# A change to a kernel

A Trainium2 kernel in raw Bass. Each change is traced through the code before it is run; then its result is given, and at the end why.

## The inputs

From the reference program:

~~~python
kernel_name = 'mk_xattn_ffn_d2_seqx_r8_6f5bc6'
~~~

The reference program's inputs, by name, type and shape:

~~~text
x: float32 [4, 256, 256]
ctx_2048: float32 [4, 512, 256]
mask_BxS2_ik0: int32 [4, 512]
L0_xattn_Wq: float32 [256, 256]
L0_xattn_bq: float32 [256]
L0_xattn_Wk: float32 [256, 256]
L0_xattn_bk: float32 [256]
L0_xattn_Wv: float32 [256, 256]
L0_xattn_bv: float32 [256]
L0_xattn_Wo: float32 [256, 256]
L0_xattn_bo: float32 [256]
L0_xattn_ln_gamma: float32 [256]
L0_xattn_ln_beta: float32 [256]
L0_xattn_residual_scale: float32 []
L0_ffn_w_router: float32 [8, 256]
L0_ffn_wg: float32 [8, 640, 256]
L0_ffn_wu: float32 [8, 640, 256]
L0_ffn_wd: float32 [8, 256, 640]
L0_ffn_sg: float32 [2, 640, 256]
L0_ffn_su: float32 [2, 640, 256]
L0_ffn_sd: float32 [2, 256, 640]
L1_xattn_Wq: float32 [256, 256]
L1_xattn_bq: float32 [256]
L1_xattn_Wkv: float32 [256, 512]
L1_xattn_bkv: float32 [512]
L1_xattn_Wp: float32 [256, 256]
L1_xattn_bp: float32 [256]
L1_ffn_Wr: float32 [256, 8]
L1_ffn_Wg: float32 [8, 256, 176]
L1_ffn_Wu: float32 [8, 256, 176]
L1_ffn_Wd: float32 [8, 176, 256]
L1_ffn_Sg: float32 [256, 704]
L1_ffn_Su: float32 [256, 704]
L1_ffn_Sd: float32 [704, 256]
L1_ffn_Wsg: float32 [256, 1]
~~~

## The kernel

This version passes the check below. Parts that the changes do not touch are left out, as marked.

~~~python
import math
from contextlib import ExitStack
import concourse.bass as bass
from concourse import mybir
F32 = mybir.dt.float32
F32R = mybir.dt.float32r
BF16 = mybir.dt.bfloat16
F16 = mybir.dt.float16
I32 = mybir.dt.int32
ALU = mybir.AluOpType
ACT = mybir.ActivationFunctionType
AX = mybir.AxisListType
P = 128
BATCH, SEQ, KEYS, D = 4, 256, 512, 256
H, HD = 16, 16
NT = BATCH * SEQ // P
NK = BATCH * KEYS // P
KT = KEYS // P
QT = SEQ // P
C = D // P
ROW = 32
# ... lines 22 to 25 left out
NE = 8
# ... lines 27 to 34 left out
        self.ring, self.ahead, self.before, self.after = ring, ahead, before, after
        self.reach, self.last = ring // steps, NE + before + after - 1
FFN0 = FeedForward("f0", width=128, steps=5, ring=5, ahead=2, before=1, after=1)
FFN1 = FeedForward("f1", width=128, steps=2, ring=6, ahead=3, before=2, after=1)
WEIGHTS = {}
# ... lines 40 to 45 left out
CUT = WEIGHTS["kv1"][0]
ROWS = {n: i * D for i, n in enumerate(("bv0", "bo0", "gamma", "beta", "bq1", "bk1", "bv1", "bp1"))}
def warm_up(pe, bank, lhs, rhs, matmuls=10):
    for _ in range(matmuls):
        pe.matmul(bank, lhs, rhs, start=True, stop=True)
# ... lines 51 to 54 left out
        self.eng, self.sh = eng, sh
# ... lines 56 to 62 left out
def setup_block(nc, sh, dram, sem):
    with ExitStack() as ctx:
# ... lines 65 to 76 left out
        with nc.Block() as block:
# ... lines 78 to 88 left out
            def _(act):
                act.dma_start(mask_i[:, :], dram["mask"]).then_inc(small_in, 16)
                act.dma_start(sh.rows[:, :], dram["rows"].to_broadcast([P, len(ROWS) * D])).then_inc(small_in, 16)
# ... lines 92 to 146 left out
def transpose_split_pe(pe, sh, turn, source, banks):
    for n in range(2 * C):
        half, c = n // C, n % C
        pe.wait_ge(sh.xn_ready, NT * turn + 4 * half + 4)
# ... lines 151 to 154 left out
def transpose_split_act(act, sh, turn, banks):
    for n in range(2 * C):
        half, c = n // C, n % C
        act.wait_ge(sh.turned, 2 * C * turn + n + 1)
        act.activation(sh.xt_hi[:, c, half * 512:(half + 1) * 512], banks[n][:, :], ACT.Copy).then_inc(sh.hi_ready, 1)
def transpose_split_dve(dve, sh, turn, banks):
    for n in range(2 * C):
        half, c = n // C, n % C
        cols = slice(half * 512, (half + 1) * 512)
        dve.wait_ge(sh.hi_ready, 2 * C * turn + n + 1)
# ... lines 165 to 167 left out
    last = None
# ... lines 169 to 174 left out
def weight(sh, name, c, lo=0, hi=None):
    at, cols = WEIGHTS[name]
    layer, at = (1, at - CUT) if at >= CUT else (0, at)
# ... lines 178 to 180 left out
def norm_dve(dve, step, sh, turn, source, stats, aggr, rstd):
# ... lines 182 to 184 left out
    dve.wait_ge(sh.std_ready, turn + 1)
    step(dve.reciprocal(rstd[:, :], rstd[:, :]))
def norm_act(act, sh, turn, rstd):
    act.wait_ge(sh.std_asked, turn + 1)
    act.activation(rstd[:, :], rstd[:, :], ACT.Sqrt).then_inc(sh.std_ready, 1)
def norm_block(nc, sh, sem, tag, router, experts, dram):
    with ExitStack() as ctx:
        def sb(name, shape, dt=F32):
            return ctx.enter_context(nc.sbuf_tensor(f"{name}_{tag}", shape, dt))
# ... lines 194 to 198 left out
        turn = 2 if router == "r0" else 5
# ... lines 200 to 208 left out
        sums = [sb(f"sums{i}", [P, 2 * NE]) for i in range(4)]
# ... lines 210 to 214 left out
        with nc.Block() as block:
# ... lines 216 to 222 left out
            def _(pe):
                transpose_split_pe(pe, sh, turn, xn, banks)
                pe.wait_ge(sh.hi_ready, 2 * C * (turn + 1))
                pe.wait_ge(sh.lo_ready, 2 * C * (turn + 1))
# ... lines 227 to 239 left out
            def _(act):
# ... lines 241 to 245 left out
                if router == "r1":
                    act.activation(gate[:, :], gate[:, :], ACT.Exp, scale=-1.0).then_inc(answered, 1)
# ... lines 248 to 322 left out
def attention0_block(nc, sh, dram, sem):
    W = QT * P
# ... lines 325 to 329 left out
    with ExitStack() as ctx:
        def sb(name, shape, dt=F32):
            return ctx.enter_context(nc.sbuf_tensor(name, shape, dt))
# ... lines 333 to 342 left out
        proj = [ctx.enter_context(nc.psum_tensor(f"proj{i}", [P, 512], F32)) for i in range(2)]
        score = [ctx.enter_context(nc.psum_tensor(f"score0_{i}", [P, 4, W], F32)) for i in range(2)]
# ... lines 345 to 349 left out
        score_done, clip_done, exp_done, pv_done = sem("score_done"), sem("clip_done"), sem("exp_done"), sem("pv_done")
        zeroed, probs_set, init, outs_done, recip_done = sem("zeroed0"), sem("probs_set"), sem("init0"), sem("outs_done"), sem("recip_done")
        v_done, v_free, turn_done, turn_free = sem("v_done"), sem("v_free"), sem("turn_done0"), sem("turn_free")
        with nc.Block() as block:
            @block.sync
            def _(sp):
                sp.dma_start(ctx_raw[:, :, :], dram["ctx"][0]).then_inc(ctx_in, 16)
                def to_slots(n, half, turn):
                    if turn is not None:
                        sp.wait_ge(slots_in[half], 16 * COPIES * turn)
                    for k, (name, parts) in enumerate((("flat_q", flat_q), ("flat_k", flat_k))):
                        sp.wait_ge(proj_lo, 2 * n + k + 1)
                        for part in range(2):
                            sp.dma_start(flat_parts[name][half, part], parts[part][:, :].bitcast(F32)).then_inc(flat_out[k], 16)
# ... lines 364 to 366 left out
                    for slot in range(SLOTS):
                        for i in range(2):
                            rows = slice(slot * ROW + i * HD, slot * ROW + (i + 1) * HD)
# ... lines 370 to 372 left out
                    for slot in range(SLOTS):
                        rows = slice(slot * ROW, (slot + 1) * ROW)
                        sp.dma_start(keys[half][rows, :, :].bitcast(F32), flat_parts["flat_k"][half, slot % 2].rearrange(
                            "(k r) n -> r k n", r=ROW)).then_inc(slots_in[half], 16)
# ... lines 377 to 391 left out
            def _(pool):
# ... lines 393 to 397 left out
                with pool.Fori(0, BATCH) as b:
                    pool.wait_ge(clip_done, 4 * QUADS * b + 2)
                    pool.sem_inc(clip_turn, 1)
                    pool.tensor_copy(exp_max_now[:, :], sh.exp_max[:, bass.ds(b * KT, KT), 0]).then_inc(max_set, 1)
                    pool.wait_ge(max_set, b + 1)
                    for g in range(QUADS):
                        group = QUADS * b + g
                        for i in range(KT):
                            pool.wait_ge(exp_done, 4 * group + i + 3)
# ... lines 407 to 411 left out
            def _(pe):
                def fill(name, half, tokens):
                    if name == "q0":
                        bank, rhs = proj[0][:, 0:W], lambda c: (sh.xt_hi[:, c, tokens], sh.xt_lo[:, c, tokens])
                    else:
                        bank, rhs = proj[1][:, :], lambda c: (ctx_hi[:, c, :], ctx_lo[:, c, :])
                    three_pass(pe, bank, lambda c: weight(sh, name, c, half * P, (half + 1) * P), rhs,
                               start=True, stop=True).then_inc(proj_done, 1)
                def fill_values(half):
                    for kt in range(KT):
                        rows = slice(kt * P, (kt + 1) * P)
# ... lines 423 to 427 left out
                def scores(quad, i):
                    half, at = quad // 2, quad % 2 * 4
# ... lines 430 to 433 left out
                def weigh(group, quad, i):
                    pe.wait_ge(clip_done, 4 * group + i + 3)
                    for h in range(4):
                        last = pe.matmul(out[quad % 2][h * ROW:(h + 1) * ROW, 0:W],
                                         values[quad // 2][:, i, quad % 2 * 4 + h, :],
                                         probs[i][:, h, :], start=i == 0, stop=i == KT - 1, skip_group_check=True)
                    last.then_inc(pv_done, 1)
# ... lines 441 to 459 left out
                with pe.Fori(0, BATCH) as b:
                    for g in range(QUADS):
                        group, n = QUADS * b + g, 2 * b + g // 2 + 2
                        batch = (b + 1) % BATCH
                        for i in range(3):
                            pe.wait_ge(exp_done, 4 * group + i + 2)
# ... lines 466 to 483 left out
                        pe.wait_ge(exp_done, 4 * group + 5)
# ... lines 485 to 497 left out
            def _(act):
# ... lines 499 to 505 left out
                def copy_outputs(group, par):
                    act.wait_ge(pv_done, 4 * group + 8)
                    act.wait_ge(turn_done, group + 2)
                    act.activation(outs[:, :], out[par][:, 0:W], ACT.Copy).then_inc(outs_done, 1)
                high(0, 0)
                high(1, 1)
                with act.Fori(0, BATCH) as b:
                    for g in range(QUADS):
                        group, par = QUADS * b + g, g % 2
                        for i in range(KT):
# ... lines 516 to 521 left out
                            act.activation(probs[i][:, :, :], score[i % 2][:, :, :], ACT.Exp,
                                           scale=HD ** -0.5).then_inc(exp_done, 1)
# ... lines 524 to 526 left out
            def _(dve):
# ... lines 528 to 533 left out
                def take_values(half, count):
                    dve.wait_ge(v_done, count)
                    at = ROWS["bv0"] + half * P
                    bias = sh.rows[:, at:at + P].rearrange("p (h d) -> p h d", h=H // 2)
                    dve.tensor_tensor(
                        values[half][:, :, :, 0:HD],
                        proj[0][:, :].rearrange("p (k h d) -> p k h d", k=KT, h=H // 2),
                        bias.unsqueeze(1).to_broadcast([P, KT, H // 2, HD]), ALU.add).then_inc(v_free, 1)
# ... lines 542 to 565 left out
                dve.sem_inc(exp_done, 2)
# ... lines 567 to 586 left out
def project_block(nc, sh, sem, tag, name):
    with ExitStack() as ctx:
        def sb(n, shape, dt=F32):
            return ctx.enter_context(nc.sbuf_tensor(f"{n}_{tag}", shape, dt))
# ... lines 591 to 593 left out
        outs = [ctx.enter_context(nc.psum_tensor(f"o_bank{n}_{tag}", [P, 512], F32)) for n in range(4)]
        turn = 1 if name == "o0" else 4
        out_done, beta_added = sem(f"out_done_{tag}"), sem(f"beta_added_{tag}")
        blank, blank_set, rows_blank = sb("blank", [P, 2 * D]), sem(f"blank_set_{tag}"), sem(f"rows_blank_{tag}")
        with nc.Block() as block:
# ... lines 599 to 607 left out
            def _(pe):
                transpose_split_pe(pe, sh, turn, sh.heads, banks)
                for t in range(NT):
                    if t % 4 == 0:
                        pe.wait_ge(sh.hi_ready, 2 * C * turn + C * (t // 4 + 1))
                        pe.wait_ge(sh.lo_ready, 2 * C * turn + C * (t // 4 + 1))
# ... lines 614 to 627 left out
            def _(dve):
# ... lines 629 to 635 left out
                def take(t):
                    dve.wait_ge(out_done, t // 2 + 1)
                    got = outs[t // 2][:, (t % 2) * D:(t % 2 + 1) * D]
# ... lines 639 to 658 left out
class Experts:
    def __init__(self, nc, ctx, sem, ffn):
        w, S, tag = ffn.width, ffn.ring, ffn.name
        def sb(n, shape, dt=F32):
            return ctx.enter_context(nc.sbuf_tensor(f"{n}_{tag}", shape, dt))
# ... lines 664 to 672 left out
        self.place = sb("place", [P, 2, NT], I32)
# ... lines 674 to 693 left out
def experts_block(nc, sh, dram, sem, own):
    ffn = own.ffn
    w, K, S, L, tag = ffn.width, ffn.steps, ffn.ring, ffn.ahead, ffn.name
    HALF = NT * P // 2
    TH = NT // 2
    G = 3
# ... lines 700 to 707 left out
    with ExitStack() as ctx:
        def sb(n, shape, dt=F32):
            return ctx.enter_context(nc.sbuf_tensor(f"{n}_{tag}", shape, dt))
# ... lines 711 to 739 left out
        def nth(step, it=0):
            return it * (GK // S) + (KA + step) // S
        with nc.Block() as block:
# ... lines 743 to 785 left out
            def _(pool):
# ... lines 787 to 793 left out
                for t in range(NT):
                    for i in range(2):
                        pool.indirect_dma_start(
                            back[i][:, t, :], None, all_out,
                            bass.IndirectOffsetOnAxis(ap=own.place[:, i, t:t + 1], axis=0)).then_inc(fetched[t // TH], 16)
# ... lines 799 to 801 left out
            def _(pe):
# ... lines 803 to 829 left out
                def rows_down(l, s):
                    bank, k = row_y[l // K % G], l % K
# ... lines 832 to 883 left out
            def _(act):
                def high(step, s, count, freed):
                    act.wait_ge(raw_in[s], count)
                    act.wait_ge(down_done, freed)
                    act.activation(hi[s][:, :], raw[s][:, :], ACT.Copy).then_inc(w_hi_done, 1)
                def rows_high(i, tile):
                    act.wait_ge(rows_turned, tile + 1)
                    act.activation(rows_hi[i % G][:, :, :].rearrange("p c n -> p (c n)"), turn_bank[:, :],
                                   ACT.Copy).then_inc(rows_hi_done, 1)
                def read_y(i, stored):
                    act.wait_ge(rows_stored[i % G], stored)
                    act.activation(rows_out[i % G][:, :, :].rearrange("p s d -> p (s d)"), row_y[i % G][:, :],
                                   ACT.Copy).then_inc(y_read, 1)
# ... lines 897 to 904 left out
                with act.Fori(0, TILES // G) as it:
                    for l in range(GK):
# ... lines 907 to 912 left out
                        act.activation(third(hid_hi, l), third(hid, l), ACT.Copy).then_inc(hi_done, 1)
# ... lines 914 to 930 left out
            def _(dve):
# ... lines 932 to 944 left out
                def hidden(u, tick, freed):
# ... lines 946 to 949 left out
                    if freed:
                        dve.wait_ge(down_done, freed)
# ... lines 952 to 955 left out
                def add(half, done):
                    dve.wait_ge(down_done, done)
                    for t in range(half * TH, (half + 1) * TH):
                        dve.scalar_tensor_tensor(
                            out=sh.x[:, t, :], in0=y[t // 2][:, (t % 2) * D:(t % 2 + 1) * D],
                            scalar=own.gate[:, t:t + 1], in1=sh.x[:, t, :], op0=ALU.mult,
                            op1=ALU.add).then_inc(added, 1)
                def mix(half, done):
                    tiles = range(half * TH, (half + 1) * TH)
                    dve.wait_ge(fetched[half], 32 * TH)
                    for i in range(2):
# ... lines 967 to 970 left out
                        dve.wait_ge(mixed, done + (i + 1) * len(tiles))
# ... lines 972 to 1006 left out
def keys1_block(nc, sh, dram, sem):
    with ExitStack() as ctx:
        def sb(n, shape, dt=F32):
            return ctx.enter_context(nc.sbuf_tensor(f"{n}_k1", shape, dt))
# ... lines 1011 to 1021 left out
        turn = [ctx.enter_context(nc.psum_tensor(f"turn{i}_k1", [P, 8 * P], BF16)) for i in range(2)]
# ... lines 1023 to 1031 left out
        STEPS = 14
        with nc.Block() as block:
# ... lines 1034 to 1039 left out
            def _(pool):
                pool.sem_inc(ctx_split, 1)
                with pool.Fori(0, BATCH + 1) as b:
                    pool.wait_ge(ctx_in, 16 * b + 16)
                    pool.wait_ge(kv_done, KT * b + 1)
# ... lines 1045 to 1054 left out
            def _(pe):
                pe.sem_inc(kv_done, 1)
                pe.sem_inc(turned, 1)
                def project(batch):
                    pe.wait_ge(ctx_split, batch + 2)
                    for kt in range(KT):
                        rows = slice(kt * P, (kt + 1) * P)
                        pe.wait_ge(kv_read, batch * KT + kt + 1)
# ... lines 1063 to 1067 left out
                with pe.Fori(0, BATCH) as b:
# ... lines 1069 to 1071 left out
                    for n in range(2 * TB):
                        pe.wait_ge(stacked, b * 2 * TB + n + 1)
                        for j in range(2 * KT):
                            hp, kt = 2 * (n % TB) + j // KT, j % KT
                            at = kt * H + 2 * hp
# ... lines 1077 to 1081 left out
            def _(act):
# ... lines 1083 to 1085 left out
                with act.Fori(0, BATCH) as b:
                    act.wait_ge(ints_ready, b + 1)
                    act.wait_ge(turned, b * 2 * TB + 1)
                    act.activation(stage_int[:, :, 0:3, :], scaled[:, :, :].unsqueeze(2).to_broadcast([P, KH, 3, HD]),
                                   ACT.Copy).then_inc(ints_staged, 1)
                    for n in range(2 * TB):
                        act.wait_ge(turned, b * 2 * TB + n + 2)
                        pair = 2 * (n % TB)
                        act.activation((sh.k_stack, sh.ki_stack)[n // TB][:, pair:pair + 2, bass.ds(b * KEYS, KEYS)],
                                       turn[n % 2][:, :].rearrange("p (h k) -> p h k", h=2),
                                       ACT.Copy).then_inc(stacked, 1)
            @block.vector
            def _(dve):
# ... lines 1099 to 1110 left out
                dve.sem_inc(kv_read, KT)
                with dve.Fori(0, BATCH) as b:
                    n = 0
                    def step(ins):
# ... lines 1115 to 1117 left out
                        dve.wait_ge(dve_step, b * STEPS + n)
                    for kt in range(KT):
                        dve.wait_ge(kv_done, b * KT + kt + 2)
                        dve.tensor_tensor(keys[:, kt * H:(kt + 1) * H, :].rearrange("p h d -> p (h d)"),
                                          kv[kt][:, 0:D], sh.rows[:, ROWS["bk1"]:ROWS["bk1"] + D], ALU.add)
                        dve.tensor_tensor(values[:, b * KT + kt, :], kv[kt][:, D:2 * D],
                                          sh.rows[:, ROWS["bv1"]:ROWS["bv1"] + D], ALU.add).then_inc(kv_read, 1)
                    dve.wait_ge(kv_read, KT + (b + 1) * KT)
                    dve.wait_ge(ints_staged, b + 1)
                    step(dve.tensor_reduce(scale[:, :], keys[:, :, :], AX.X, ALU.max, apply_absolute_value=True))
# ... lines 1128 to 1132 left out
                    dve.tensor_copy(sh.k_scale[:, bass.ds(b * KT, KT), :], scale[:, :].rearrange("p (k h) -> p k h", k=KT))
# ... lines 1134 to 1145 left out
                    assert n == STEPS
                    dve.sem_inc(stage_done, 1)
                vstep = Chain(dve, sh)
                dve.tensor_reduce(v_most[:, :], values[:, :, :].rearrange("p k j -> p j k"), AX.X, ALU.max,
# ... lines 1150 to 1157 left out
def queries1_block(nc, sh, sem):
    with ExitStack() as ctx:
        def sb(n, shape, dt=F32):
            return ctx.enter_context(nc.sbuf_tensor(f"{n}_q1", shape, dt))
        TH = NT * H
        queries = sh.heads[:, :, :].rearrange("p t (h d) -> p (t h) d", h=H)
        inverse = sb("inverse", [P, TH])
        stage = sb("stage", [P, TH, 4, HD], BF16)
        bank = [ctx.enter_context(nc.psum_tensor(f"q_bank{i}", [P, 512], F32)) for i in range(4)]
        turn = [ctx.enter_context(nc.psum_tensor(f"turn{i}_q1", [P, 8 * P], BF16)) for i in range(2)]
        q_done, staged, turned, stacked = sem("q_done"), sem("staged_q1"), sem("turned_q1"), sem("stacked_q1")
        with nc.Block() as block:
            @block.tensor
            def _(pe):
                for t in range(NT):
                    cols = slice(t * P, (t + 1) * P)
                    last = three_pass(pe, bank[t // 2][:, (t % 2) * D:(t % 2 + 1) * D],
# ... lines 1175 to 1178 left out
                for n in range(TH // 16):
# ... lines 1180 to 1182 left out
                    for j in range(8):
                        pair = 8 * n + j
                        last = pe.transpose(turn[n % 2][:, j * P:(j + 1) * P],
# ... lines 1186 to 1189 left out
            def _(act):
                for n in range(TH // 16):
                    act.wait_ge(turned, n + 1)
                    act.activation(sh.q_stack[:, 8 * n:8 * n + 8, :],
                                   turn[n % 2][:, :].rearrange("p (h k) -> p h k", h=8),
                                   ACT.Copy).then_inc(stacked, 1)
            @block.vector
            def _(dve):
                step = Chain(dve, sh)
                def take(t):
                    dve.wait_ge(q_done, t // 2 + 1)
                    return dve.scalar_tensor_tensor(
                        out=sh.heads[:, t, :], in0=bank[t // 2][:, (t % 2) * D:(t % 2 + 1) * D], scalar=HD ** -0.5,
                        in1=sh.bq1_scaled[:, :], op0=ALU.mult, op1=ALU.add)
                step.each((dve.memset(stage[:, :, 3, :], 0.0), dve.memset(sh.q_stage[:, :, 3, :], 0.0)))
                for half in range(2):
# ... lines 1206 to 1208 left out
                    step(dve.tensor_reduce(scale, queries[:, own, :], AX.X, ALU.max, apply_absolute_value=True))
# ... lines 1210 to 1213 left out
                    step.each(dve.tensor_scalar(stage[:, own, part, :], queries[:, own, :], MAGIC, -MAGIC,
                                                ALU.add, ALU.add) for part in range(3))
                    dve.sem_inc(staged, 1)
                    now, parts = queries[:, own, :], sh.q_stage[:, own, :, :]
                    step(dve.tensor_scalar(now, now, MAGIC, -MAGIC, ALU.add, ALU.add))
                    step(dve.tensor_tensor(now, now, scale.unsqueeze(2).to_broadcast([P, TH // 2, HD]), ALU.mult))
                    step(dve.tensor_copy(parts[:, :, 0, :], now))
                    step(dve.tensor_tensor(now, now, parts[:, :, 0, :], ALU.subtract))
                    step(dve.tensor_copy(parts[:, :, 1, :], now))
                    step(dve.tensor_tensor(parts[:, :, 2, :], now, parts[:, :, 1, :], ALU.subtract))
                step(dve.tensor_scalar(sh.q_scale_neg[:, :, 0], sh.q_scale[:, :, 0], -1.0, None, ALU.mult))
def attention1_block(nc, sh, sem):
    PAIRS, HALF = H // 2, NT // 2
    GROUPS = 2 * PAIRS
    CHUNKS = NK
    UNITS = HALF * NK * P // 512
# ... lines 1230 to 1242 stand in the diff
        v_sums = sb("v_sums", [P, 2, 2, H, HD], F16)
        v_pairs = exps[EXPS - 1][:, :, :].bitcast(F16).rearrange("p a (m i h d) -> p (a m) i h d", m=2, i=2, h=H)
# ... lines 1245 to 1325 stand in the diff
                def weigh(first):
                    group, c = first // CHUNKS, first % CHUNKS
                    pe.wait_ge(round_done, first + 2)
                    for shifted in (True, False) if c % 8 == 6 else (True,):
                        for i in range(2):
                            for h in range(2):
# ... lines 1332 to 1338 stand in the diff
                    last.then_inc(pv_done, 1)
                for n in range(UNITS):
                    look_scores(n, (1, 0))
                for n in range(UNITS, AHEAD):
                    if n == UNITS:
# ... lines 1344 to 1368 stand in the diff
                    p, half = pair_half(group)
                    rows = slice(half * HALF, (half + 1) * HALF)
                    stage = sh.q_stage[:, :, :, :].rearrange("p (t h) a d -> p t h a d", h=H)[
                        :, rows, 2 * p:2 * p + 2, 3, 0:9].rearrange("p t h (a b) -> p t h b a", b=3)
                    scale = sh.q_scale_neg[:, :, 0].rearrange("p (t h) -> p t h", h=H)[:, rows, 2 * p:2 * p + 2]
                    def over(tile):
                        return tile[:, :, :].unsqueeze(3).to_broadcast([P, HALF, 2, 3])
                    pool.wait_ge(top_done, group + 1)
                    pool.tensor_tensor(shift[:, :, :], top[:, :, :], scale, ALU.mult).then_inc(shift_set, 1)
                    pool.wait_ge(shift_set, 6 * group + 1)
                    pool.tensor_scalar(shift[:, :, :], shift[:, :, :], 1.0, LN255, ALU.mult, ALU.add).then_inc(shift_set, 1)
                    pool.wait_ge(shift_set, 6 * group + 2)
                    pool.tensor_copy(stage[:, :, :, 0, :], over(shift)).then_inc(shift_set, 1)
                    pool.wait_ge(shift_set, 6 * group + 3)
                    pool.tensor_tensor(rest[:, :, :], shift[:, :, :], stage[:, :, :, 0, 0], ALU.subtract).then_inc(shift_set, 1)
                    pool.wait_ge(shift_set, 6 * group + 4)
# ... lines 1385 to 1389 left out
                def scale_heads(group):
                    p, half = pair_half(group)
                    pool.wait_ge(heads_done, group + 1)
                    own = sh.heads[:, half * HALF:(half + 1) * HALF, p * 2 * HD:(p + 1) * 2 * HD]
                    pool.tensor_tensor(own, own, sh.v_scale[:, p * 2 * HD:(p + 1) * 2 * HD].unsqueeze(1).to_broadcast(
                        [P, HALF, 2 * HD]), ALU.mult).then_inc(scaled, 1)
                pool.memset(sum_col[:, :], 0.0).then_inc(init, 1)
                pool.tensor_tensor(fold[:, :], sh.ident[:, 0:2 * ROW], sh.ident[:, 2 * ROW:4 * ROW], ALU.add).then_inc(init, 1)
                pool.memset(back[:, :], -SHIFT).then_inc(init, 1)
                pool.wait_ge(init, 3)
                pool.memset(sum_col[:, HD:HD + 1], 1.0).then_inc(init, 1)
                v_four = sh.v_int[:, :, :, 0:HD].rearrange("p (m s i) h d -> p m s i h d", s=2, i=2)
                for i in range(2):
                    pool.tensor_tensor(v_pairs[:, :, i, :, :], v_four[:, :, 0, i, :, :], v_four[:, :, 1, i, :, :],
                                       ALU.subtract).then_inc(init, 1)
                pool.wait_ge(init, 6)
                v_two = v_pairs.rearrange("p (q m) i h d -> p q m i h d", m=2)
                for q in range(2):
                    pool.tensor_tensor(v_sums[:, q, :, :, :], v_two[:, q, 0, :, :, :], v_two[:, q, 1, :, :, :],
                                       ALU.add).then_inc(init, 1)
                pool.wait_ge(init, 8)
                set_shift(0)
                for step in range(STEPS):
                    pool.wait_ge(exp_done, 2 * step + 2)
                    if step >= ROUNDED:
                        pool.wait_ge(pv_done, (step - ROUNDED) // 2 + 1)
                    pool.tensor_scalar(rounded[step % ROUNDED][:, :, :], exps[step % EXPS][:, :, :], 1.0,
# ... lines 1417 to 1423 stand in the diff
            @block.scalar
            def _(act):
                act.wait_ge(init, 8)
                for step in range(STEPS + TAKE_AT + 1):
                    group, c = step // CHUNKS, step % CHUNKS
                    if step < STEPS:
                        if step >= EXPS:
                            act.wait_ge(sums_done, 2 * ((step - EXPS) // 2) + 2)
# ... lines 1432 to 1451 stand in the diff
                        dve.wait_ge(look_read, at + 1)
                        if group:
# ... lines 1454 to 1468 stand in the diff
                    own = sh.heads[:, half * HALF:(half + 1) * HALF, p * 2 * HD:(p + 1) * 2 * HD].rearrange(
                        "p t (h d) -> p t h d", h=2)
                    dve.tensor_tensor(own, got[:, :, :, 0:HD], recip[:, :, :].unsqueeze(3).to_broadcast(
                        [P, HALF, 2, HD]), ALU.mult).then_inc(look_read, 1)
                    dve.wait_ge(look_read, at + 1)
                    dve.sem_inc(heads_done, 1)
                for n in range(AHEAD):
                    if n == UNITS:
                        take_queries(0)
                    reduce(n)
                for step in range(STEPS):
                    if step + AHEAD < GROUPS * UNITS:
# ... lines 1481 to 1487 stand in the diff
def store_block(nc, sh, out, sem):
    stored = sem("stored")
    with nc.Block() as block:
        @block.sync
        def _(sp):
            sp.dma_start(out, sh.x[:, :, :]).then_inc(stored, 16)
            sp.wait_ge(stored, 16)
def build_program(nc, dram, out):
    with ExitStack() as ctx:
        def sb(name, shape, dt=F32):
            return ctx.enter_context(nc.sbuf_tensor(name, shape, dt))
        def sem(name):
            return ctx.enter_context(nc.semaphore(name))
        sh = Shared()
        sh.dve_step, sh.dve_steps = sem("dve_step"), 0
        sh.std_asked, sh.std_ready, sh.xn_ready, sh.turned, sh.hi_ready, sh.lo_ready = (
            sem(n) for n in ("std_asked", "std_ready", "xn_ready", "xn_turned", "hi_ready", "lo_ready"))
        sh.x, sh.heads = sb("x", [P, NT, D]), sb("heads", [P, NT, D])
        w1_hi, w1_lo = sb("w1_hi", [P, WCOLS - CUT], F32R), sb("w1_lo", [P, WCOLS - CUT], F32R)
        sh.xt_hi, sh.xt_lo = sb("xt_hi", [P, C, NT * P], F32R), sb("xt_lo", [P, C, NT * P], F32R)
        sh.rows, sh.rs, sh.rs_bo = sb("rows", [P, len(ROWS) * D]), sb("rs", [P, 1]), sb("rs_bo", [P, D])
        sh.bq1_scaled = sb("bq1_scaled", [P, D])
        sh.bias_q0, sh.bias_k0 = sb("bias_q0", [P, C]), sb("bias_k0", [P, C])
        sh.exp_max, sh.exp_min = sb("exp_max", [P, NK, 1]), sb("exp_min", [P, 1])
        sh.ident, sh.ident_bf, sh.ident_half = sb("ident", [P, P]), sb("ident_bf", [P, P], BF16), sb("ident_half", [P, P], F16)
        sh.priority = sb("priority", [P, NE])
        sh.before_me, sh.all_ones = sb("before_me", [P, P], BF16), sb("all_ones", [P, P], BF16)
        sh.tile_no = sb("tile_no", [P, TILES])
        sh.rows_in = nc.dram_tensor("expert_rows_in", (TILES + 3, TILE // P, P, D), F32, kind="Internal").ap()
        sh.rows_out = nc.dram_tensor("expert_rows_out", (TILES + 1, TILE // P, P, D), F32, kind="Internal").ap()
        with ExitStack() as first:
            w0_hi = first.enter_context(nc.sbuf_tensor("w0_hi", [P, CUT], F32R))
            w0_lo = first.enter_context(nc.sbuf_tensor("w0_lo", [P, CUT], F32R))
# ... lines 1521 to 1524 left out
            experts = Experts(nc, first, sem, FFN0)
            norm_block(nc, sh, sem, "n1", "r0", experts, dram)
            experts_block(nc, sh, dram, sem, experts)
        with ExitStack() as second:
            def sb2(name, shape, dt=F32):
                return second.enter_context(nc.sbuf_tensor(name, shape, dt))
            sh.k_stack, sh.ki_stack = (sb2(n, [P, H // 2, NK * P], BF16) for n in ("k_stack", "ki_stack"))
            sh.v_int, sh.v_scale = sb2("v_int", [P, NK, H, ROW], F16), sb2("v_scale", [P, D])
            sh.k_scale = sb2("k_scale", [P, NK, H])
            keys1_block(nc, sh, dram, sem)
            sh.q_stack = sb2("q_stack", [P, NT * H // 2, P], BF16)
# ... lines 1536 to 1554 left out
def _layout(np, a):
# ... lines 1556 to 1566 left out
    T["rows"] = np.concatenate([a["L0_xattn_bv"], a["L0_xattn_bo"], a["L0_xattn_ln_gamma"], a["L0_xattn_ln_beta"],
# ... lines 1568 to 1576 left out
    slots.append(_slots(np, a["L1_ffn_Sg"], a["L1_ffn_Su"], a["L1_ffn_Sd"], FFN1.width))
# ... lines 1578 to 1594 left out
~~~

## The check

Each version is built for the chip and then run in the instruction-level simulator with its race detector on. The run must end, and the outputs must be finite and agree with the reference within bounds. A version can fail by a data race, a semaphore race, a deadlock, NaN or inf, wrong values, a read of memory that it has not written, or a refusal by the build. The simulator fills memory that was never written with NaN and refuses most reads of bytes that still belong to an earlier tile.

## Change 1, to the kernel above

~~~diff
--- before.py
+++ after.py
@@ -1230,13 +1230,14 @@
     STEPS = GROUPS * CHUNKS
     AHEAD = CHUNKS + 5
     QW = HALF * P
-    EXPS, ROUNDED = 4, 4
-    TURN_AT, OUT_AT, TAKE_AT = 14, 6, 3
+    EXPS, ROUNDED, SCORES = 4, 6, 3
+    TURN_AT, OUT_AT, TAKE_AT = 14, 6, 1
     with ExitStack() as ctx:
         def sb(n, shape, dt=F32):
             return ctx.enter_context(nc.sbuf_tensor(f"{n}_a1", shape, dt))
         exps = [sb(f"exps{i}", [P, 2, QW]) for i in range(EXPS)]
-        rounded = [sb(f"rounded{i}", [P, 2, QW], F16) for i in range(ROUNDED)]
+        rounded = [sb(f"rounded{i}", [P, 2, QW], F16) for i in range(ROUNDED - 2)]
+        rounded += [sh.rows[:, i * QW:(i + 1) * QW].bitcast(F16).rearrange("p (h q) -> p h q", h=2) for i in range(2)]
         q_now = [sb(f"q_now{i}", [P, QW], BF16) for i in range(2)]
         most = [sb(f"most{i}", [P, HALF, 2, UNITS // HALF]) for i in range(2)]
         top, shift, rest = (sb(n, [P, HALF, 2]) for n in ("top", "shift", "rest"))
@@ -1245,81 +1246,86 @@
         taken, recip, back = sb("taken", [P, QW]), sb("recip", [P, HALF, 2]), sb("back", [P, QW], F16)
         sum_col, fold = sb("sum_col", [P, ROW]), sb("fold", [P, 2 * ROW])
         look = [ctx.enter_context(nc.psum_tensor(f"look{i}", [P, 2, 512], F32)) for i in range(2)]
-        score = [ctx.enter_context(nc.psum_tensor(f"score1_{i}", [P, 512], F32)) for i in range(2)]
-        out = [ctx.enter_context(nc.psum_tensor(f"out1_{i}", [P, 512], F32)) for i in range(2)]
+        score = [ctx.enter_context(nc.psum_tensor(f"score1_{i}", [P, 512], F32)) for i in range(SCORES)]
+        out = ctx.enter_context(nc.psum_tensor("out1", [P, 512], F32))
         look_done, look_read, top_done, shift_set = (sem(f"{n}_a1") for n in ("look_done", "look_read", "top_done", "shift_set"))
         score_done, exp_done, round_done = sem("score_done_a1"), sem("exp_done_a1"), sem("round_done")
         sums_done, pv_done, out_taken, heads_done, scaled = (
             sem(f"{n}_a1") for n in ("sums_done", "pv_done", "out_taken", "heads_done", "scaled"))
         init, recip_done = sem("init_a1"), sem("recip_done_a1")
-        def looks_before(step):
-            if step < 0:
-                return 0
-            return (min(step + AHEAD, GROUPS * UNITS) + 1 + min((step + CHUNKS - 1 - TURN_AT) // CHUNKS, GROUPS - 1)
-                    + max((step + CHUNKS - 1 - OUT_AT) // CHUNKS - 1, 0))
-        def turn_place(group):
-            if group == 0:
-                return UNITS
-            step = CHUNKS * (group - 1) + TURN_AT
-            return looks_before(step) + (step + AHEAD < GROUPS * UNITS)
-        def out_place(group):
-            step = CHUNKS * (group + 1) + OUT_AT
-            return looks_before(step) + (step + AHEAD < GROUPS * UNITS)
-        def look_place(n):
-            return n + (n >= UNITS) if n < AHEAD else looks_before(n - AHEAD)
+        fills = [("look", n) for n in range(UNITS)] + [("turn", 0)] + [("look", n) for n in range(UNITS, AHEAD)]
+        same_bank = set()
+        for step in range(STEPS):
+            group, c = step // CHUNKS, step % CHUNKS
+            if step + AHEAD < GROUPS * UNITS:
+                if c == OUT_AT + 1 and group:
+                    same_bank.add(len(fills))
+                fills.append(("look", step + AHEAD))
+            if c == TURN_AT and group + 1 < GROUPS:
+                fills.append(("turn", group + 1))
+            if c == OUT_AT + 1 and group:
+                fills.append(("out", group - 1))
+        fills.append(("out", GROUPS - 1))
+        place, bank_of, freed, last_in, now = {}, {}, {}, {}, 1
+        for at, fill in enumerate(fills):
+            now = now if at in same_bank else 1 - now
+            place[fill], bank_of[fill], freed[fill] = at, now, last_in.get(now, -1) + 1
+            last_in[now] = at
         def pair_half(group):
             return group % PAIRS, group // PAIRS
         with nc.Block() as block:
             @block.tensor
             def _(pe):
                 def look_scores(n, heads):
-                    (p, half), at = pair_half(n // UNITS), look_place(n)
+                    (p, half), fill = pair_half(n // UNITS), ("look", n)
                     t, kc = half * HALF + n % UNITS // KT, n % KT
-                    if at >= 2:
-                        pe.wait_ge(look_read, at - 1)
+                    if freed[fill]:
+                        pe.wait_ge(look_read, freed[fill])
                     for h in heads:
                         rows = slice(64 * h, 64 * h + 64)
-                        last = pe.matmul(look[at % 2][:, h, :], sh.q_stack[rows, t * PAIRS + p, :],
+                        last = pe.matmul(look[bank_of[fill]][:, h, :], sh.q_stack[rows, t * PAIRS + p, :],
                                          sh.k_stack[rows, p, kc * 512:(kc + 1) * 512], start=True, stop=True)
-                    if heads[-1] == 0:
+                    if len(heads) == 2 or heads[0] == 0:
                         last.then_inc(look_done, 1)
                 def turn_queries(group):
-                    (p, half), at = pair_half(group), turn_place(group)
-                    pe.wait_ge(look_read, at - 1)
+                    (p, half), fill = pair_half(group), ("turn", group)
+                    pe.wait_ge(look_read, freed[fill])
                     pe.wait_ge(shift_set, 6 * group + 6)
-                    bank = look[at % 2][:, 0, 0:QW // 2].bitcast(BF16)
+                    bank = look[bank_of[fill]][:, 0, 0:QW // 2].bitcast(BF16)
                     for t in range(HALF):
                         row = (half * HALF + t) * H + 2 * p
                         last = pe.transpose(bank[:, t * P:(t + 1) * P],
                                             sh.q_stage[:, row:row + 2, :, :].rearrange("p h a d -> p (h a d)"),
                                             sh.ident_bf[:, :])
                     last.then_inc(look_done, 1)
-                def fold_out(group):
-                    at = out_place(group)
-                    pe.wait_ge(look_read, at - 1)
-                    pe.wait_ge(out_taken, group + 1)
-                    for t in range(HALF):
-                        last = pe.matmul(look[at % 2][:, 0, t * 2 * ROW:(t + 1) * 2 * ROW], taken[:, t * P:(t + 1) * P],
+                def fold_out(group, tiles):
+                    fill = ("out", group)
+                    if tiles[0] == 0:
+                        pe.wait_ge(look_read, freed[fill])
+                        pe.wait_ge(out_taken, group + 1)
+                    for t in tiles:
+                        last = pe.matmul(look[bank_of[fill]][:, 0, t * 2 * ROW:(t + 1) * 2 * ROW], taken[:, t * P:(t + 1) * P],
                                          fold[:, :], start=t == 0, stop=True, skip_group_check=True)
-                    last.then_inc(look_done, 1)
+                    if tiles[-1] == HALF - 1:
+                        last.then_inc(look_done, 1)
                 def scores(step, h):
-                    group, c = step // CHUNKS, step % CHUNKS
-                    if step:
-                        pe.wait_ge(exp_done, 2 * step - 1 + h)
+                    group, c, n = step // CHUNKS, step % CHUNKS, 2 * step + h
+                    if n >= SCORES:
+                        pe.wait_ge(exp_done, n - SCORES + 1)
                     if c == 0 and h == 0:
-                        pe.wait_ge(look_read, turn_place(group) + 1)
+                        pe.wait_ge(look_read, place["turn", group] + 1)
                     rows = slice(64 * h, 64 * h + 64)
-                    pe.matmul(score[h][:, :], sh.ki_stack[rows, group % PAIRS, c * P:(c + 1) * P],
+                    pe.matmul(score[n % SCORES][:, :], sh.ki_stack[rows, group % PAIRS, c * P:(c + 1) * P],
                               q_now[group % 2][rows, :], start=True, stop=True).then_inc(score_done, 1)
                 def sums(first, part):
                     group = first // CHUNKS
                     pe.wait_ge(exp_done, 2 * first + 4)
-                    if first % CHUNKS == 0 and part == 0 and group >= 2:
-                        pe.wait_ge(out_taken, group - 1)
+                    if first % CHUNKS == 0 and part == 0 and group:
+                        pe.wait_ge(out_taken, group)
                     for i in range(2):
                         for h in range(2):
                             rows = slice((2 * i + h) * ROW, (2 * i + h + 1) * ROW)
-                            last = pe.matmul(out[group % 2][rows, part * 256:(part + 1) * 256], sum_col[:, :],
+                            last = pe.matmul(out[rows, part * 256:(part + 1) * 256], sum_col[:, :],
                                              exps[(first + i) % EXPS][:, h, part * 256:(part + 1) * 256],
                                              start=first % CHUNKS == 0 and part == 0, stop=False, skip_group_check=True)
                     last.then_inc(sums_done, 1)
@@ -1332,7 +1338,7 @@
                                 rows, head = slice((2 * i + h) * ROW, (2 * i + h + 1) * ROW), 2 * (group % PAIRS) + h
                                 if not shifted:
                                     rows = slice(rows.start, rows.start + HD)
-                                last = pe.matmul(out[group % 2][rows, :],
+                                last = pe.matmul(out[rows, :],
                                                  sh.v_int[:, c + i, head, :] if shifted else v_sums[:, c // 8, i, head, :],
                                                  rounded[(first + i) % ROUNDED][:, h, :] if shifted else back[:, :],
                                                  start=False, stop=c == CHUNKS - 2 and not shifted, skip_group_check=True)
@@ -1344,25 +1350,31 @@
                         turn_queries(0)
                     look_scores(n, (1, 0))
                 pe.wait_ge(init, 8)
-                for step in range(STEPS + 3):
+                for step in range(STEPS + 4):
+                    group, c = step // CHUNKS, step % CHUNKS
                     ahead = step + AHEAD < GROUPS * UNITS
-                    if ahead:
-                        look_scores(step + AHEAD, (1,))
                     if step < STEPS:
                         scores(step, 0)
                     if ahead:
-                        look_scores(step + AHEAD, (0,))
+                        look_scores(step + AHEAD, (1, 0))
                     if step < STEPS:
                         scores(step, 1)
-                    if 2 <= step < STEPS + 2:
+                    if 2 <= step < STEPS + 2 and (c not in (2, 3) or group in (0, GROUPS)):
                         sums((step - 2) // 2 * 2, (step - 2) % 2)
-                    if step >= 3 and step % 2 == 1:
+                    elif c == 3 and step < STEPS:
+                        sums(step - 3, 0)
+                        sums(step - 3, 1)
+                    if c == 1 and group:
                         weigh(step - 3)
-                    if step % CHUNKS == TURN_AT and step // CHUNKS + 1 < GROUPS:
-                        turn_queries(step // CHUNKS + 1)
-                    if step % CHUNKS == OUT_AT and step > CHUNKS:
-                        fold_out(step // CHUNKS - 1)
-                fold_out(GROUPS - 1)
+                    if c % 2 == 0 and c != 2 and 4 <= step <= STEPS:
+                        weigh(step - 4)
+                    if c == TURN_AT and group + 1 < GROUPS:
+                        turn_queries(group + 1)
+                    if c == OUT_AT and 0 < group < GROUPS:
+                        fold_out(group - 1, (0, 1))
+                    if c == OUT_AT + 1 and 0 < group < GROUPS:
+                        fold_out(group - 1, (2, 3))
+                fold_out(GROUPS - 1, range(HALF))
             @block.gpsimd
             def _(pool):
                 def set_shift(group):
@@ -1417,7 +1429,7 @@
                                        -SHIFT if step // 2 % 2 else SHIFT, ALU.mult, ALU.add).then_inc(round_done, 1)
                     if step % CHUNKS == TURN_AT - 3 and step // CHUNKS + 1 < GROUPS:
                         set_shift(step // CHUNKS + 1)
-                    if step % CHUNKS == OUT_AT + 3 and step > CHUNKS:
+                    if step % CHUNKS == OUT_AT + 4 and step > CHUNKS:
                         scale_heads(step // CHUNKS - 1)
                 scale_heads(GROUPS - 1)
                 pool.wait_ge(scaled, GROUPS)
@@ -1432,20 +1444,20 @@
                             act.wait_ge(round_done, step - EXPS + 1)
                         for h in range(2):
                             act.wait_ge(score_done, 2 * step + h + 1)
-                            act.activation(exps[step % EXPS][:, h, :], score[h][:, :], ACT.Exp,
+                            act.activation(exps[step % EXPS][:, h, :], score[(2 * step + h) % SCORES][:, :], ACT.Exp,
                                            scale=sh.k_scale[:, c, 2 * (group % PAIRS) + h:2 * (group % PAIRS) + h + 1]
                                            ).then_inc(exp_done, 1)
                     if c == TAKE_AT and group >= 1:
                         act.wait_ge(pv_done, group * CHUNKS // 2)
                         if group >= 2:
-                            act.wait_ge(look_done, out_place(group - 2) + 1)
-                        act.activation(taken[:, :], out[(group - 1) % 2][:, :], ACT.Copy).then_inc(out_taken, 1)
+                            act.wait_ge(look_done, place["out", group - 2] + 1)
+                        act.activation(taken[:, :], out[:, :], ACT.Copy).then_inc(out_taken, 1)
             @block.vector
             def _(dve):
                 def reduce(n):
-                    at = look_place(n)
+                    at = place["look", n]
                     dve.wait_ge(look_done, at + 1)
-                    dve.tensor_reduce(most[n // UNITS % 2][:, n % UNITS // KT, :, n % KT], look[at % 2][:, :, :], AX.X,
+                    dve.tensor_reduce(most[n // UNITS % 2][:, n % UNITS // KT, :, n % KT], look[bank_of["look", n]][:, :, :], AX.X,
                                       ALU.max).then_inc(look_read, 1)
                     if n % UNITS == UNITS - 1:
                         group = n // UNITS
@@ -1454,15 +1466,15 @@
                             dve.wait_ge(shift_set, 6 * group)
                         dve.tensor_reduce(top[:, :, :], most[group % 2][:, :, :, :], AX.X, ALU.max).then_inc(top_done, 1)
                 def take_queries(group):
-                    at = turn_place(group)
+                    at = place["turn", group]
                     dve.wait_ge(look_done, at + 1)
                     if group >= 2:
                         dve.wait_ge(score_done, 2 * CHUNKS * (group - 1))
                     dve.tensor_copy(q_now[group % 2][:, :],
-                                    look[at % 2][:, 0, 0:QW // 2].bitcast(BF16)).then_inc(look_read, 1)
+                                    look[bank_of["turn", group]][:, 0, 0:QW // 2].bitcast(BF16)).then_inc(look_read, 1)
                 def finish(group):
-                    (p, half), at = pair_half(group), out_place(group)
-                    got = look[at % 2][:, 0, 0:2 * ROW * HALF].rearrange("p (t h d) -> p t h d", t=HALF, h=2)
+                    (p, half), at = pair_half(group), place["out", group]
+                    got = look[bank_of["out", group]][:, 0, 0:2 * ROW * HALF].rearrange("p (t h d) -> p t h d", t=HALF, h=2)
                     dve.wait_ge(look_done, at + 1)
                     dve.reciprocal(recip[:, :, :], got[:, :, :, HD]).then_inc(recip_done, 1)
                     dve.wait_ge(recip_done, group + 1)
@@ -1481,7 +1493,7 @@
                         reduce(step + AHEAD)
                     if step % CHUNKS == TURN_AT and step // CHUNKS + 1 < GROUPS:
                         take_queries(step // CHUNKS + 1)
-                    if step % CHUNKS == OUT_AT and step > CHUNKS:
+                    if step % CHUNKS == OUT_AT + 1 and step > CHUNKS:
                         finish(step // CHUNKS - 1)
                 finish(GROUPS - 1)
                 dve.wait_ge(scaled, GROUPS)
~~~

### Trace

1. Hunks, in order.
   - Constants: `ROUNDED` goes 4 to 6, `SCORES = 3`, `TAKE_AT` goes 3 to 1. Two `rounded` buffers become fp16 views of `sh.rows`.
   - PSUM: three `score` banks and a single `out`. The closed-form place functions become a `fills` list with `place`, `bank_of`, `freed`.
   - PE: new look/turn/fold waits and banks, fold split in two parts, scores on ring `n % SCORES`, `sums` waiting `out_taken >= group`, `weigh` on the single `out`, and a rewritten step loop.
   - Pool: `scale_heads` at c = 10. ACT: ring of three, take at c = 1. DVE: looked-up places and banks, `finish` at c = 7.

2. Sizes. CHUNKS = 16, PAIRS = 8, HALF = 4, GROUPS = 16, UNITS = 4·16·128/512 = 16, STEPS = 256, AHEAD = 21, QW = 512. PSUM: `look` 2×2 banks, `score` 3, `out` 1, so 8 of 8. It fits exactly. SBUF keeps four `rounded` allocations, as before.

3. The views in `sh.rows`. `sh.rows` holds 8·256 = 2048 fp32 columns. The views take 0:512 and 512:1024, each 1024 fp16 = [2, 512], so the bounds hold. Columns 0:1023 are `bv0`, `bo0`, `gamma`, `beta`. Is any of these read during or after this block? The printed layer-1 users (`bk1`, `bv1`) are columns 1280 to 1791 and sit in the earlier `keys1_block`. `queries1_block` uses `bq1_scaled`. `bp1` starts at 1792. The data come from `L0_xattn_...`. The deciding lines of `project_block` (take) and the norm are left out; printed lines show no later read of the four. Slicing, bitcast and rearrange are the same forms as in `v_pairs`, and pool writes fp16 SBUF, which is legal.

4. Fill order and banks. Places 0..15 are looks on banks 0,1,...; turn 0 is place 16, bank 0, `freed` = 15 (place 14 plus 1). Looks 16..20 follow. DVE issues `reduce` 0..15, `take_queries(0)`, `reduce` 16..20: the same order. In steady state both sides have look(step+21), turn at c = 14, out at c = 7 after the look.
   Middle trip, group g ≥ 1: let look at c = 6 be bank X. At c = 7 the index is in `same_bank`, so that look is X as well, and out gets 1-X. PE writes fold tiles 0,1 at c = 6 into 1-X, the c = 7 look into X, then tiles 2,3 into 1-X. The out `freed` is place(look c = 5)+1, the last user of 1-X. The c = 7 look waits for the c = 6 read. Look c = 8 is X, freed by the c = 7 read; look c = 9 is 1-X, freed by the `finish` read. Every reuse waits on its last reader.

5. Does the out fill's `look_done` count match? The c = 7 look increments before the last fold part does, so out is place+1. `finish` waits `at + 1`, hence never reads after only tiles 0,1. Do the fold flags survive the split? t = 0 starts the bank; t = 1..3 find clear bits on fresh columns and overwrite. Only X, score and `out` banks are started in between. The Trainium skill (PSUM page) limits a start to the one bank and its written quadrants, so tiles 0,1 survive.

6. Tail of the fills. Looks stop after step 234 (c = 10 of group 14). Turn 15 comes at step 238, out 14 at step 247, out 15 after the loop. PE turns at 238, folds (0,1) at 246 and (2,3) at 247 with no look between, then `fold_out(15, range(4))`. DVE matches with `finish(14)` at 247 and a final `finish(15)`.

7. Score ring. n = 3 waits `exp_done >= 1`, the read of n = 0. In general n waits n-2, which is exactly the exp of n-3. ACT reads `(2*step+h) % SCORES`, the same slot, and exps run in n order. Adjacent row-tile matmuls (h = 0, 1) hit different banks.
   `q_now`: c = 0 waits the turn's read; `take_queries` waits 32·(group-1) scores, all of group-2.

8. The sums schedule. Group 0: steps 2,3 give first 0 parts 0,1. For g ≥ 1, steps 16g and 16g+1 give first 16g-2. Steps 16g+2 and 16g+3 skip the first branch, and c = 3 issues first 16g, both parts. Step 16g+4 gives 16g+2. The last are steps 256, 257 with first 254. All 256 calls occur once, in order.
   ACT at step 16g+4 needs `sums_done >= 16g+2`, reached at PE step 16g+3. At step 16g+2 it needs 16g, reached at PE step 16g+1.

9. The weigh schedule. Steps 4,6,...,14 give 0..10; step 16 gives 12, step 17 gives 14; step 20 gives 16. c = 2 is excluded. End: step 256 gives 252, step 257 (c = 1, group = 16) gives 254. That makes 128 calls, and the loop reaches 259. Each `weigh(first)` follows both parts of its sums: sums(16g-2, 1) precedes weigh(16g-2) within step 16g+1, and sums(16g) at c = 3 precedes weigh at c = 4.

10. Single `out` bank: can ACT's copy meet a PE write? ACT waits `pv_done >= 8g`, i.e. weigh(16g-2) at PE step 16g+1, the last `out` write there. PE matmuls complete in order, per the tensor-engine page of the Trainium skill, so earlier sums are in. Nothing touches `out` at c = 2. At c = 3, `sums(16g, 0)` waits `out_taken >= g`. The start in part 0 then clears each of the four quadrants; part 1 overwrites clean columns. Reader and writer are separated.
    `taken`: ACT waits `place["out", group-2]+1`, so the previous fold has finished with it. The last take is ACT step 257, inside `range(258)`.

11. Could the tight take form a cycle? ACT at 16g+1 does its exps, then needs weigh(16g-2). That needs `round_done >= 16g`. Pool step 16g-1 needs exp of 16g-1 and `pv_done >= 8g-3`, weigh(16g-8), issued at c = 12. PE ahead of that weigh, at step 16g+1, needs at most exp n = 32g, which ACT has done. Then PE at 16g+3 needs `exp_done >= 32g+5`, the h = 0 exp of step 16g+2, which needs only sums of 16g-2. It drains.
    Pool at 16g+6 needs weigh(16g), PE step 16g+4. That PE step needs exps through 16g+3, which need `round_done >= 16g`. No cycle.

12. `rounded` ring of six. Pool step 6 waits `pv_done >= 1`, weigh(0), which read slots 0,1; step 7 likewise. PE reads `(first+i) % 6`. `pool.scale_heads` at c = 10 waits for `finish` at c = 7, which depends on PE step 7 and `out_taken`, neither needing pool step 10. `set_shift` at c = 11 needs the c = 10 look; PE reaches that with exps of step 9 and rounds of step 6.

13. Forecast. Riskiest on printed lines is the reuse of single `out` at c = 3, closed by `pe.wait_ge(out_taken, group)`. The remaining doubt is an unprinted later read of the first four rows of `sh.rows`; none is visible. The version should pass.

Verdict before the run: it passes the check (chance of passing: 87 in 100).

### Result

The version passed the check. It also gave the right result on a Trainium2 chip.

## Why change 1 passed

A near version deadlocked:

~~~text
DeadlockException: Deadlock detected!
simulate(): machine quiescent with 24 timeline(s) still parked — deadlock:
  The program has branches, so an instruction said to be still to come may never run.
  Core 0: ACT is stuck at I-11243 (EventSemaphore, just before kernel.py:1454): pv_done_a1 (Sem203) is 127 and must be >= 128. Everything found on this core that adds to it has run; PE I-8644 (Matmult, kernel.py:1341) is the last in program order.
  Core 0: PL is stuck at I-9665 (TensorTensor, kernel.py:1406): heads_done_a1 (Sem205) is 15 and must be >= 16. DVE I-11947 (EventSemaphore, just after kernel.py:1483) would add 1, but comes 2 instructions after I-11943, where DVE is stuck
~~~

From that version to this one:

~~~diff
--- before.py
+++ after.py
@@ -1367,5 +1367,5 @@
                     if c == 1 and group:
                         weigh(step - 3)
-                    if c % 2 == 0 and c != 2 and 4 <= step < STEPS:
+                    if c % 2 == 0 and c != 2 and 4 <= step <= STEPS:
                         weigh(step - 4)
                     if c == TURN_AT and group + 1 < GROUPS:
~~~

The new `weigh` schedule is the easiest place to lose work. Because `out` is single, the calls after a group boundary are moved: `if c == 1 and group` takes the group's last pair, `c != 2` skips the usual slot, and the remaining even steps use `weigh(step - 4)`. With `4 <= step <= STEPS` the second branch runs at 127 even steps minus the 15 with c = 2, so 112 times. The c = 1 branch adds 16. That makes 128 calls, one per pair, each ending in one increment of `pv_done`.

ACT's last take is at step 257, group 16: `act.wait_ge(pv_done, group * CHUNKS // 2)` asks for 128. Step 256 must therefore issue `weigh(252)`, and `<= STEPS` admits it.

The near version has `step < STEPS`, which drops exactly that call. Its message says `pv_done_a1` is 127 and must be 128, with every found increment already run. `heads_done_a1` at 15 likely follows: no final take, so no `fold_out(GROUPS - 1)` result and no last `finish`.

The single `out` is protected by `pe.wait_ge(out_taken, group)` before the first `sums` of the next group. The rule is from the code: a wait's total must not exceed the increments that the code issues, those outside the loops included.

The trace in hindsight. The forecast was right. Step 9 decided it: it recounts to 128 calls and places `weigh(252)` at step 256, the call the near version lacks. Step 10 closes the reuse of `out`.

Step 5 is false in listing `out` among the banks started between the two fold parts: `sums` starts it only for the first pair of a group, at c = 3 (step 2 in group 0). Its conclusion stands.

Step 11 is false where the exp of step 16g+2 "needs only sums of 16g-2": ACT also waits `round_done` for 16g+2-4+1 = 16g-1, and runs after the take at 16g+1. Its conclusion stands.

Step 12 is false in "exps of step 9 and rounds of step 6": before the c = 10 look, PE needs exps through step 8 (`exp_done` 32g+18) and, through the `weigh` at c = 8, rounds through step 5 (`round_done` 16g+6).

Step 3 rested on left-out lines for later reads of the first four rows; the passing check and the chip's right result leave no sign of one.

To carry over. When a software-pipelined call is moved to different steps around a group boundary, count its calls over the whole loop, the drain steps after the last regular step included, and compare the total with the consumer's final wait.
